# A change to a kernel

A Trainium2 kernel in raw Bass. Each change is traced through the code before it is run; then its result is given, and at the end why.

## The inputs

From the reference program:

~~~python
kernel_name = 'mk_rec_standalone_d1_rec_r8_0dc4d7'
~~~

The reference program's inputs, by name, type and shape:

~~~text
r_x_idx: int32 [2048, 26]
L0_rec_embed_table: float32 [26, 12500, 16]
L0_rec_w1_table: float32 [26, 12500]
L0_rec_w1_bias: float32 [1]
L0_rec_mlp_w1: float32 [416, 400]
L0_rec_mlp_b1: float32 [400]
L0_rec_mlp_w2: float32 [400, 400]
L0_rec_mlp_b2: float32 [400]
L0_rec_mlp_w3: float32 [400, 1]
L0_rec_mlp_b3: float32 [1]
L0_rec_cin_w0: float32 [128, 26, 26]
L0_rec_cin_w1: float32 [128, 128, 26]
L0_rec_cin_w2: float32 [128, 128, 26]
L0_rec_lin_w: float32 [384, 1]
L0_rec_lin_b: float32 [1]
~~~

## The kernel

This version passes the check below. Parts that the changes do not touch are left out, as marked.

~~~python
from contextlib import ExitStack
import numpy as np
import concourse.bass as bass
# ... lines 4 to 9 stand in the diff
AX = mybir.AxisListType
P = 128
BANK = 512
QUAD = BANK // P
GROUPS = (9, 9, 8)
LOOKS = 4
FIRST_LOOK = 3
LEAD = 2
EARLY = 18
COLS = 98
WIDE = 26
SHARES = 4
def look_tables():
    rows = np.arange(P)[:, None] + P * np.arange(SHARES)[None, :]
    return rows.astype(np.float32), np.broadcast_to(np.arange(WIDE, dtype=np.float32), (P, WIDE))
# ... lines 25 to 69 left out
def deepfm_cin_kernel(nc, x_idx, rows, w1_bias, mlp_w1, mlp_b1, mlp_w2, mlp_b2, mlp_w3, mlp_b3,
                      cin_w0, cin_w1, cin_w2, lin_w, lin_b, out):
    N, F = x_idx.shape
    R = rows.shape[1]
    D = R - 1
    V = rows.shape[0] // F
    K = cin_w0.shape[0]
    H = mlp_w1.shape[1]
    T = N // P
    HALF = F // 2
    N1, N2, N3 = GROUPS
    F2, F3 = N1, N1 + N2
    NW = sum(n * (n + 1) // 2 for n in GROUPS)
    ROW1 = NW
    NROW = NW + 1
    ORD = [N1 * N1, N2 * N2, N3 * N3]
    X12, X13, X23 = N1 * N2, N1 * N3, N2 * N3
    NX_ = X12 + X13 + X23
    WO = [0, ORD[0], ORD[0] + ORD[1]]
    XO = sum(ORD)
    LINO = XO + NX_
    NCOL = LINO + F
    NC = 3
    LIN = 96
    CK = [P, P, LIN + F]
    NQ = 4
    NU = NQ * NC
    NX = 2
    NPROD = NX + NU
    RING = 3
    C8 = D // 2
    XR = 2 * F
    ONE = XR
    LO = 64
    XK = LO + XR
    HR = H - 3 * P
    REST = LO + HR + 1
    HALF_P = P // 2
    LAST = V - COLS * (P - 1)
    YCOL = BANK - T
    assert COLS * P >= V > COLS * (P - 1) and WIDE * SHARES >= COLS and WIDE * R <= YCOL and K * F <= 2 * COLS * R
    assert K == P and XR < LO and NROW < P and NX_ - P - 1 == LIN and D == 16 and N % P == 0 and F == sum(GROUPS) and X12 <= P
    with ExitStack() as ctx:
        def sb(name, shape, dt=F32):
            return ctx.enter_context(nc.sbuf_tensor(name, shape, dt))
        def psum(name):
            return ctx.enter_context(nc.psum_tensor(name, [P, BANK], F32))
        def sem(name):
            return ctx.enter_context(nc.semaphore(name))
# ... lines 119 to 131 left out
        EMB = 3
        emb = [sb(f"emb{t}", [P, F, R]) for t in range(EMB)]
        by_pos = sb("by_pos", [P, D, F])
        xt = [sb(f"xt{b}", [P, C8, P], F32R) for b in range(2)]
# ... lines 136 to 139 left out
        left = room_a[:, 0:2 * BANK].rearrange("p (q n) -> p q n", q=2)
        folded = room_a[:, 2 * BANK:2 * BANK + P]
        sums = sb("sums", [P, 3 * BANK])
        acc = [sums[:, q * BANK:(q + 1) * BANK] for q in range(2)]
        prod_sum = sums[:, 2 * BANK:3 * BANK]
# ... lines 145 to 160 left out
        LW = COLS * R
        w1_space = sb("w1_space", [P, 2 * LW])
        w1 = w1_space[:, 0:K * F].rearrange("p (k f) -> p k f", f=F)
        m1_space = sb("m1_space", [P, 2 * LW])
        m1_raw = m1_space[:, 0:C8 * H].rearrange("p (c h) -> p c h", h=H)
# ... lines 166 to 170 left out
        look_v = sb("look_v", [P, T, LOOKS])
        look_row = sb("look_row", [P, T, LOOKS])
        look_col = sb("look_col", [P, T, LOOKS])
# ... lines 174 to 182 stand in the diff
        m_lin2 = sb("m_lin2", [P, F + 1])
        b_a = room_a[:, F * F:].rearrange("p (f g) -> p f g", g=F + 1)
# ... lines 185 to 200 stand in the diff
        by_row = sb("by_row", [P, 6, P])
        zw_hi = sb("zw_hi", [P, NC, P], F32R)
        zw_lo = sb("zw_lo", [P, NC, P], F32R)
        zt_hi = sb("zt_hi", [P, 2, LO + XR + LO], F32R)
        zt_lo = sb("zt_lo", [P, 2, LO + XR + LO], F32R)
        m1_hi = sb("m1_hi", [P, C8, H], F32R)
        m1_lo = sb("m1_lo", [P, C8 // 2, H], F32R)
        x_two = sb("x_two", [P, C8 // 2, P], F32R)
        m2_raw = w2_space[:, 0:4 * H].rearrange("p (c h) -> p c h", h=H)
# ... lines 210 to 224 left out
        y = sb("y", [P, T])
        ones = sb("ones", [P, 1])
# ... lines 227 to 233 stand in the diff
        ps_mlp = psum("ps_mlp")
        ps_y = psum("ps_y")
        idx0_in, idx_in, ix_step, ix_ready = sem("idx0_in"), sem("idx_in"), sem("ix_step"), sem("ix_ready")
        base_ready, tables_in, pick_in = sem("base_ready"), sem("tables_in"), sem("pick_in")
# ... lines 238 to 244 stand in the diff
        t_copied = sem("t_copied")
        y_blocks, yl_block, s_blocks = sem("y_blocks"), sem("yl_block"), sem("s_blocks")
        y_copied, y_stored = sem("y_copied"), [sem(f"y_stored{n}") for n in range(7)]
# ... lines 248 to 252 left out
        zt_hi_ready, zt_lo_ready = sem("zt_hi_ready"), sem("zt_lo_ready")
        m1_hi_ready, m2_hi_ready = sem("m1_hi_ready"), sem("m2_hi_ready")
        m1_lo_ready, m2_lo_ready, bias_ready = sem("m1_lo_ready"), sem("m2_lo_ready"), sem("bias_ready")
        look_zeroed, look_in, look_step = sem("look_zeroed"), [sem(f"look_in{i}") for i in range(LOOKS)], sem("look_step")
# ... lines 257 to 260 left out
        look_masked, looked = sem("look_masked"), sem("looked")
        gathered = [sem(f"gathered{t}") for t in range(T)]
        gathered_late = sem("gathered_late")
        by_pos_ready = sem("by_pos_ready")
# ... lines 265 to 269 left out
        quad_done, q_bank_free = sem("quad_done"), sem("q_bank_free")
        third_done, prod_ready, y_done = sem("third_done"), sem("prod_ready"), sem("y_done")
        tri_prod, tri_added, prod_added, folds = sem("tri_prod"), sem("tri_added"), sem("prod_added"), sem("folds")
# ... lines 273 to 275 left out
        h2_done, mlp_done, row_sums = sem("h2_done"), sem("mlp_done"), sem("row_sums")
# ... lines 277 to 283 left out
        def looks(t):
# ... lines 285 to 298 stand in the diff
            name, g, c0, col, ab, n_b, n_c, n_d = BLOCKS[n]
            n_a, here = GROUPS[g], {"y12": y12, "y13": y13, "y23": y23}[name]
            run = n_c * n_d
            order = [[run, n_a], [n_a * run, n_b]] if ab else [[run, n_b * n_a]]
            eng.dma_start(bass.AP(y_dram[n].tensor, y_dram[n].offset, order + [[1, run]]),
                          here[:, c0:c0 + run]).then_inc(y_stored[n], 16)
        def move(eng, n):
            name, g, c0, col, ab, n_b, n_c, n_d = BLOCKS[n]
            n_a = GROUPS[g]
            eng.wait_ge(y_stored[n], 16)
# ... lines 309 to 311 left out
        def move_lin(eng, g, col, n, row, offset, st_a):
            n_a = GROUPS[g]
# ... lines 314 to 323 stand in the diff
            sp.dma_start(idx_raw[:, 0:1, :], by_tile[:, 0:1, :]).then_inc(idx0_in, 16)
            sp.dma_start(idx_raw[:, 1:T, :], by_tile[:, 1:T, :]).then_inc(idx_in, 16)
            for h in range(2):
                ls = slice(HALF_P * h, HALF_P * (h + 1))
                sp.dma_start(w2[0:HALF_P, ls], cin_w2[0:HALF_P, ls]).then_inc(w2_in[h], 16)
            sp.wait_ge(w2_in[0], 16 * 2)
# ... lines 330 to 343 stand in the diff
            sp.wait_ge(moved_zeroed, 1)
            move(sp, 0)
            move(sp, 1)
            sp.wait_ge(y_stored[6], 16)
# ... lines 348 to 357 left out
            sp.wait_ge(look_zeroed, 1)
            for i in range(LOOKS):
                if i == 2:
                    sp.wait_ge(m2_zeroed, 1)
                    sp.dma_start(m2_raw[:, 0:3, :], mlp_w2[0:3 * P, :].rearrange("(c k) h -> k c h", k=P)).then_inc(m2_in, 16)
                    for r in (0, 32, LO):
                        sp.dma_start(m2_raw[r:r + HR, 3, :], mlp_w2[3 * P:H, :]).then_inc(m2_in, 16)
# ... lines 365 to 370 stand in the diff
                        "(p c) r -> p (c r)", c=COLS)).then_inc(look_in[i], 16)
# ... lines 372 to 383 stand in the diff
            sp.wait_ge(out_stored, 16)
# ... lines 385 to 401 left out
        def across(mat, g, h, width, swapped=False):
# ... lines 403 to 408 left out
        def _(act):
# ... lines 410 to 412 left out
            for h in range(2):
                ls = slice(HALF_P * h, HALF_P * (h + 1))
                act.dma_start(w2[HALF_P:P, ls], cin_w2[HALF_P:P, ls]).then_inc(w2_in[h], 16)
            act.wait_ge(w2_in[0], 16 * 2)
            for h in range(2):
                ls = slice(HALF_P * h, HALF_P * (h + 1))
# ... lines 419 to 437 stand in the diff
                               within(w0, g, F), ACT.Copy).then_inc(ap_ready, 1)
            def sum_first(t):
                act.activation(first_all[:], emb[t % EMB][:, :, D], ACT.Copy,
                               accum_out=first[:, t:t + 1]).then_inc(row_sums, 1)
            def copy_last_early():
                act.wait_ge(gathered[T - 1], 16 * EARLY)
                act.wait_ge(looked, look_no(T - 1, LOOKS))
                for fs in (slice(0, EARLY), slice(F - LOOKS, F)):
                    act.activation(by_pos[:, :, fs], emb[(T - 1) % EMB][:, fs, 0:D].rearrange("p f d -> p d f"), ACT.Copy)
            def copy_last_late():
                fs = slice(EARLY, F - LOOKS)
# ... lines 449 to 462 stand in the diff
                act.activation(xt[t % 2][0:XR, 4 * h:4 * h + 4, :], ps, ACT.Copy).then_inc(hi_ready, 1)
            def x_pairs(t):
                act.activation(x_two[0:XR], xt[t % 2][0:XR, 0:C8:2, :].bitcast(F32), ACT.Copy)
                act.activation(x_two[LO:XK], xt[t % 2][0:XR, 1:C8:2, :].bitcast(F32), ACT.Copy).then_inc(x_two_ready, 1)
            def x_full(t, h):
                act.wait_ge(lo_ready, x_no(t, h) + 1)
                act.activation(x32[t % 2][LO * h:LO * h + XR],
                               ps_s[x_no(t, h) % RING][0:XR, :].rearrange("p (c n) -> p c n", c=4),
                               ACT.Copy).then_inc(x32_ready, 1)
            def square(t, u):
                q, c = divmod(u, NC)
                ps, k = ps_s[s_no(t, u) % RING], (P, P, LIN)[c]
                act.wait_ge(filled, s_no(t, u) + 1)
                act.activation(z_hi[0:k, c, :], ps[0:k, :], ACT.Square)
                if c == 2:
                    act.activation(z_hi[LIN:LIN + F, c, :], ps[LIN:LIN + F, :], ACT.Copy)
                if c == 0:
                    if NQ * t + q >= 2:
                        act.wait_ge(prod_ready, NQ * t + q - 1)
                    act.activation(left[0:k, q % 2, :], ps[0:k, :], ACT.Square)
                act.activation(ps[0:k, :], ps[0:k, :], ACT.Square).then_inc(hi_ready, 1)
# ... lines 484 to 491 left out
            def hidden1_high(t):
                act.wait_ge(h1t_done, t + 1)
                act.activation(h1t_rest[:], ps_mlp[0:REST, 3 * P:BANK], ACT.Copy)
                act.activation(h1t_hi[:], ps_mlp[:, 0:3 * P].rearrange("p (c n) -> p c n", c=3),
                               ACT.Copy).then_inc(h1t_hi_ready, 1)
            def look_high(i):
                act.wait_ge(look_in[i], 48)
                act.activation(look_hi[i][:], look_raw[i][:], ACT.Copy).then_inc(look_hi_ready, 1)
            def second_high():
                act.wait_ge(m2_in, 16 * 6)
                act.activation(m2_hi[:], m2_raw[:, 0:3, :], ACT.Copy).then_inc(m2_hi_ready, 1)
# ... lines 503 to 510 stand in the diff
                        copy_last_late()
# ... lines 512 to 517 left out
                    if u == 7:
# ... lines 519 to 528 stand in the diff
                sum_first(t)
            act.wait_ge(b_done, 1)
            for h in range(2):
                act.activation(b_a[:, HALF * h:HALF * (h + 1), :],
                               ps_q[h][:, 0:HALF * (F + 1)].rearrange("p (f g) -> p f g", g=F + 1),
                               ACT.Copy).then_inc(b_copied, 1)
# ... lines 535 to 542 left out
            act.activation(y13, ps_y[0:X13, 0:X13 + X23], ACT.Copy).then_inc(y_copied, 1)
            act.activation(y23, ps_y[0:X23, X13 + X23:X13 + 2 * X23], ACT.Copy).then_inc(y_copied, 1)
            act.wait_ge(yl_block, 1)
            act.activation(yl, ps_s[2][0:F, 0:2 * NX_], ACT.Copy).then_inc(y_copied, 1)
            act.wait_ge(y_copied, 4)
            act.dma_start(yl_dram, yl).then_inc(y_stored[6], 16)
# ... lines 549 to 555 stand in the diff
            act.wait_ge(y_stored[6], 16)
            move_lin(act, 1, 0, N1, F2, NX_, N1)
            move_lin(act, 1, F3, N3, F2, X12 + X13, N3)
            move(act, 4)
            move_lin(act, 2, 0, N1, F3, NX_ + X12, N1)
            move_lin(act, 2, F2, N2, F3, NX_ + X12 + X13, N2)
            x_high(0, 0)
# ... lines 563 to 570 stand in the diff
                act.activation(by_row[0:k, n, 0:w], by_row_ps(n)[0:k, 0:w], ACT.Copy).then_inc(by_row_copied, 1)
            for c, k in ((1, P), (2, LIN)):
                act.activation(zw_hi[0:k, c, 0:NROW], by_row_ps(c + 3)[0:k, 0:NROW], ACT.Copy,
                               scale=0.5).then_inc(zw_hi_ready, 1)
            act.wait_ge(t_step, 2)
            act.wait_ge(const_ready, CONSTS)
# ... lines 577 to 594 left out
        def _(dve):
# ... lines 596 to 629 left out
            dve.scalar_tensor_tensor(look_key[:], look_share[:], float(P), look_row[:], ALU.mult,
# ... lines 631 to 660 stand in the diff
                                  across(w0, g, h, F), across(w0, g, h, F, True), ALU.add).then_inc(ap_ready, 1)
# ... lines 662 to 674 left out
            def times_left(t, q):
                dve.wait_ge(quad_done, NQ * t + q + 1)
                ps = ps_q[q % 2][0:NROW, :]
                dve.tensor_tensor(ps if q else acc[0][0:NROW, :], ps, left[0:NROW, q % 2, :],
                                  ALU.mult).then_inc(prod_ready, 1)
                if q == 0:
                    dve.nop().then_inc(q_bank_free, 1)
            def sum_of(q):
                return acc[q % 2] if q < NQ - 1 else prod_sum
            def add_product(t, q):
                dve.wait_ge(prod_ready, NQ * t + q + 1)
                if q == 3:
                    dve.wait_ge(tri_added, t + 1)
                    dve.wait_ge(q_bank_free, NQ * t + q)
                    if t:
                        dve.wait_ge(folds, t)
                dve.tensor_tensor(sum_of(q)[0:NROW, :], ps_q[q % 2][0:NROW, :], acc[(q - 1) % 2][0:NROW, :],
                                  ALU.add).then_inc(q_bank_free, 1)
# ... lines 693 to 701 left out
            def fold(t):
                dve.wait_ge(q_bank_free, NQ * t + NQ)
                if t:
                    dve.wait_ge(y_done, t)
                dve.tensor_reduce(folded[0:NROW, :], prod_sum[0:NROW, :].rearrange("p (j n) -> p n j", j=QUAD), AX.X,
                                  ALU.add).then_inc(folds, 1)
# ... lines 708 to 713 left out
            def hidden2(t):
                dve.wait_ge(h2_done, t + 1)
                dve.scalar_tensor_tensor(h2w3, ps_mlp[:, 0:H], 0.0, w3_all[:], ALU.max, ALU.mult,
                                         accum_out=mlp_out[:, t:t + 1]).then_inc(mlp_done, 1)
            def tile(t):
                for u in range(NC, NU):
# ... lines 720 to 731 left out
                    if looks(t + LEAD):
                        if u in PICKED:
# ... lines 734 to 739 stand in the diff
                times_third(t - 1)
                add_third(t - 1)
                add_product(t - 1, NQ - 1)
# ... lines 743 to 746 left out
                for u in range(NC):
# ... lines 748 to 759 stand in the diff
                fold(t - 1)
                hidden2(t - 1)
                z_low(t, 2)
            def second_low():
                dve.wait_ge(m2_hi_ready, 2)
                dve.tensor_tensor(m2_lo[:], m2_raw[:, 0:3, :], m2_hi[:].bitcast(F32), ALU.subtract).then_inc(m2_lo_ready, 1)
# ... lines 766 to 771 left out
            def keys_to_one_hot(t, i):
                if i == 0:
                    dve.wait_ge(keys_in[t % 2], 16 * ((t - FIRST_LOOK) // 2 + 1))
                n = look_no(t, i)
                if n >= 2:
                    dve.wait_ge(rows_out, n - 1)
                dve.tensor_tensor(one_hot[n % 2][:], key_row[t % 2][:, i:i + 1, :].to_broadcast([P, SHARES, P]),
                                  share_row.unsqueeze(2).to_broadcast([P, SHARES, P]),
                                  ALU.is_equal).then_inc(one_hot_ready, 1)
            def pick_row(t, i):
                n = look_no(t, i)
                dve.wait_ge(rows_out, n + 1)
                if t >= EMB:
                    dve.wait_ge(by_pos_ready, 2 * (t - EMB + 1))
                    dve.wait_ge(row_sums, t - EMB + 1)
                by_place = ps_y[:, 0:WIDE * R].rearrange("p (c r) -> p c r", r=R)
                dve.scalar_tensor_tensor(by_place, place.unsqueeze(2).to_broadcast([P, WIDE, R]),
                                         look_place[:, t, i:i + 1], by_place, ALU.is_equal,
                                         ALU.mult).then_inc(look_masked, 1)
                dve.wait_ge(look_masked, n + 1)
                dve.tensor_reduce(emb[t % EMB][:, F - LOOKS + i, :], by_place.rearrange("p c r -> p r c"), AX.X,
                                  ALU.add).then_inc(looked, 1)
            dve.wait_ge(b_copied, 2)
            for g, h, c, n in ACROSS:
# ... lines 796 to 810 stand in the diff
                dve.tensor_tensor(total[0:ORD[g], g, :], ps[0:ORD[g], 0:NCOL], moved[0:ORD[g], g, :],
# ... lines 812 to 816 left out
            dve.wait_ge(const_ready, CONSTS)
# ... lines 818 to 834 stand in the diff
                                         ALU.subtract).then_inc(zw_lo_ready, 1)
            for e in range(2):
                c = LO + F * e + F3
                dve.wait_ge(zt_hi_ready, e + 1)
                dve.scalar_tensor_tensor(zt_lo[0:X12, e, c:c + N3], t_pad[:, LIN + F3:LIN + F], 0.5,
                                         zt_hi[0:X12, e, c:c + N3].bitcast(F32), ALU.mult,
                                         ALU.subtract).then_inc(zt_lo_ready, 1)
            dve.wait_ge(zw_hi_ready, 3)
            dve.tensor_tensor(zw_lo[LIN:LIN + F, 2, 0:NW], ps_q[0][LIN:LIN + F, 0:NW],
                              zw_hi[LIN:LIN + F, 2, 0:NW].bitcast(F32), ALU.subtract).then_inc(zw_lo_ready, 1)
            z_low(0, 0)
            z_low(0, 1)
            dve.wait_ge(zw_hi_ready, 4)
# ... lines 848 to 853 stand in the diff
                    start_tile(t + 1)
                elif t + 1 < T:
# ... lines 856 to 858 left out
            dve.wait_ge(mlp_done, T)
            dve.wait_ge(bias_ready, 1)
            dve.scalar_tensor_tensor(partial[:], mlp_out[:], bias[:, 0:1], first[:], ALU.add,
# ... lines 862 to 870 stand in the diff
        @block.tensor
        def _(pe):
# ... lines 873 to 889 stand in the diff
            pe.transpose(ps_s[0][0:T * LOOKS, 0:P], look_key[:].rearrange("p t i -> p (t i)"), ident).then_inc(keys_out, 1)
# ... lines 891 to 905 left out
            for c, n, m in ((X1, N1, N2), (X2, N1, N3), (X3, N2, N3)):
                o = NX_ + c - XO
                mm = pe.matmul(ps_s[2][0:F, o:o + n * m].rearrange("p (b a) -> p b a", a=n), bp[:, LINO:NCOL],
# ... lines 909 to 921 left out
            def x_half(t, h):
                ps = ring_bank(x_no(t, h))
                pe.wait_ge(by_pos_ready, 2 * t + h + 1)
                for c in range(4):
                    d = 2 * (4 * h + c)
                    mm = pe.transpose(ps[0:XR, c * P:(c + 1) * P],
                                      by_pos[:, d:d + 2, :].rearrange("p d f -> p (d f)"), ident)
                mm.then_inc(filled, 1)
            def picked(t, u):
                q, c = divmod(u, NC)
                h, e = divmod(q, 2)
                ps = ring_bank(s_no(t, u))
                if u in (1, 2):
                    pe.wait_ge(x32_ready, 2 * t + u)
                if c == 0:
                    pe.wait_ge(lo_ready, x_no(t, h) + 1)
                pe.matmul(ps[0:CK[c], :], pick[:, e, c * P:c * P + CK[c]], xt[t % 2][:, 4 * h:4 * h + 4, :],
                          start=True, stop=True).then_inc(filled, 1)
            def main(t, u):
# ... lines 941 to 952 left out
                mm = pe.matmul(ps, hi_w, hi_x, start=False, stop=(c == NC - 1))
                if c == 1:
# ... lines 955 to 959 left out
                    mt = pe.matmul(ps_t[0:XK, :], zt_hi[:, e, w], hi_x, start=False, stop=(q == NQ - 1))
                    if q == NQ - 1:
                        mt.then_inc(third_done, 1)
# ... lines 963 to 977 stand in the diff
                pe.wait_ge(lo_ready, x_no(t, 1) + 1)
                for c in range(C8):
                    pe.matmul(ps_mlp[:, 0:H], x[0:XK, c, :], m1_hi[0:XK, c, :], start=(c == 0), stop=False)
                pe.wait_ge(x_two_ready, t + 1)
                for c in range(C8 // 2):
                    mm = pe.matmul(ps_mlp[:, 0:H], x_two[0:XK, c, :], m1_lo[0:XK, c, :], start=False,
                                   stop=(c == C8 // 2 - 1))
                mm.then_inc(h1_done, 1)
            def hidden1_transposed(t):
                pe.wait_ge(h1_ready, t + 1)
                for c, k in ((0, P), (1, P), (2, P), (3, REST)):
                    mm = pe.transpose(ps_mlp[0:k, c * P:(c + 1) * P], h1[:, c * P:c * P + k], ident)
                mm.then_inc(h1t_done, 1)
            def hidden2(t):
                if t == 0:
                    pe.wait_ge(m2_hi_ready, 2)
                    pe.wait_ge(m2_lo_ready, 2)
                pe.wait_ge(h1t_lo_ready, t + 1)
                for c in range(3):
                    pe.matmul(ps_mlp[:, 0:H], h1t_lo[:, c, :], m2_hi[:, c, :], start=(c == 0), stop=False)
                    pe.matmul(ps_mlp[:, 0:H], h1t_hi[:, c, :], m2_lo[:, c, :], start=False, stop=False)
                    pe.matmul(ps_mlp[:, 0:H], h1t_hi[:, c, :], m2_hi[:, c, :], start=False, stop=False)
                mm = pe.matmul(ps_mlp[:, 0:H], h1t_rest[:], m2_rest[:], start=False, stop=True)
                mm.then_inc(h2_done, 1)
            def look_rows(t, i):
# ... lines 1003 to 1008 left out
                for j in range(SHARES):
# ... lines 1010 to 1012 left out
                    mm = pe.matmul(o, one_hot[n % 2][:, j, :], look_lo[i][:, ws], start=False, stop=(j == SHARES - 1))
# ... lines 1014 to 1020 left out
            for n, col, k in blocks:
                if n != 3:
                    o, j = by_row_ps(n)[0:k, ROW1:NROW], n if n < 3 else n - 1
                    pe.matmul(o, ap_[:, col:col + k], lin[:, 0:1], start=(n % 4 == 0), stop=False)
                    pe.matmul(o, ident[0:k, 0:k], fm[0:k, j:j + 1], start=False, stop=False)
# ... lines 1026 to 1031 stand in the diff
                    mm = pe.matmul(by_row_ps(n)[0:k, 0:NW], total[0:ORD[g], g, col:col + k], to_sq[0:ORD[g], g, 0:NW],
                                   start=False, stop=(g == 2 and n in (1, 4)))
            mm.then_inc(by_row_done, 1)
# ... lines 1035 to 1041 left out
            pe.matmul(zlin, t_pad[:], cross_sq[0:X12, 0, 0:NW], start=False, stop=True).then_inc(zlin_done, 1)
            za = ps_t[:, 0:NROW]
            for g in range(3):
                pe.matmul(za, to_sq[0:ORD[g], g, :], by_row[0:ORD[g], g, 0:NROW], start=(g == 0), stop=False)
# ... lines 1046 to 1063 stand in the diff
                        hidden2(t)
# ... lines 1065 to 1088 stand in the diff
    from concourse.bass_utils import run_bass_kernel_spmd
    nc = bacc.Bacc("TRN2", target_bir_lowering=False, num_devices=1)
    emb = np.ascontiguousarray(inputs["L0_rec_embed_table"])
# ... lines 1092 to 1098 left out
    w1 = arrays["mlp_w1"]
# ... lines 1100 to 1104 left out
~~~

## The check

Each version is built for the chip and then run in the instruction-level simulator with its race detector on. The run must end, and the outputs must be finite and agree with the reference within bounds. A version can fail by a data race, a semaphore race, a deadlock, NaN or inf, wrong values, a read of memory that it has not written, or a refusal by the build. The simulator fills memory that was never written with NaN and refuses most reads of bytes that still belong to an earlier tile. The race detector takes semaphore waits and drains, with what follows from them, as order. Queue order serves between TensorE's matmuls and transposes, except in the row-tile case below; on another engine it does not order a compute instruction's write after an earlier compute instruction's read, whatever the distance. It also counts as data races, when nothing orders them, two engines on one PSUM bank and 32-partition quadrant, reads included; two matmuls from different row tiles of one tiling mode into one bank and quadrant; and two Pool instructions in which different Q7 cores both read or both write the same 16 partitions, the cores being counted from each operand's start partition. A wait on an engine's compute instruction covers its earlier compute instructions. Most reads of SBUF or PSUM bytes last written under another tensor's name are refused, padding included.

## Change 1, to the kernel above

~~~diff
--- before.py
+++ after.py
@@ -4,6 +4,7 @@
 from concourse import mybir
 F32 = mybir.dt.float32
 F32R = mybir.dt.float32r
+F16 = mybir.dt.float16
 I32 = mybir.dt.int32
 ALU = mybir.AluOpType
 ACT = mybir.ActivationFunctionType
@@ -174,9 +175,8 @@
         look_share = sb("look_share", [P, T, LOOKS])
         look_key = sb("look_key", [P, T, LOOKS])
         look_place = sb("look_place", [P, T, LOOKS])
-        room_b = sb("room_b", [P, 8 * P])
-        key_row = [room_b[:, b * LOOKS * P:(b + 1) * LOOKS * P].rearrange("p (i n) -> p i n", i=LOOKS) for b in range(2)]
-        key_t = sb("key_t", [T * LOOKS, P])
+        key_row = [sb(f"key_row{b}", [P, LOOKS, P], F16) for b in range(2)]
+        key_t = sb("key_t", [T * LOOKS, P], F16)
         one_hot = [sb(f"one_hot{b}", [P, SHARES, P], F32R) for b in range(2)]
         w2 = sb("w2", [P, K, F])
         lin = sb("lin", [P, 3])
@@ -185,16 +185,14 @@
         assert LINO + NCOL <= 3 * BANK
         ap_ = sums[:, 0:LINO]
         bp = sums[:, LINO:LINO + NCOL]
-        y12 = room_b[0:X12, 0:NX_]
-        y13 = room_b[0:X13, NX_:NX_ + X13 + X23]
-        y23 = room_b[0:X23, NX_ + X13 + X23:NX_ + X13 + 2 * X23]
-        yl = room_b[0:F, 8 * P - 2 * NX_:8 * P]
+        y12 = m1_space[0:X12, 0:NX_]
+        y13 = m1_space[0:X13, NX_:NX_ + X13 + X23]
+        y23 = m1_space[0:X23, NX_ + X13 + X23:NX_ + X13 + 2 * X23]
+        yl = m1_space[0:F, LW:LW + 2 * NX_]
         t_moved = sb("t_moved", [X12, 2, N3])
         t_own = sb("t_own", [X12, N3])
         t_part = sb("t_part", [X12, N3])
         t_pad = sb("t_pad", [X12, LIN + F])
-        w2_turn = m1_space[:, 0:K * F].rearrange("p (f k) -> p f k", k=K)
-        w1_turn = w2[:].rearrange("p k f -> p (k f)").rearrange("p (f k) -> p f k", k=K)
         w2_space = w2[:].rearrange("p k f -> p (k f)")
         moved = w2_space[:, 0:3 * NCOL].rearrange("p (g c) -> p g c", g=3)
         total = w2_space[:, 3 * NCOL:6 * NCOL].rearrange("p (g c) -> p g c", g=3)
@@ -227,7 +225,7 @@
         y_dram = [nc.dram_tensor(f"y{n}_scratch", (BLOCKS[n][5] * GROUPS[BLOCKS[n][1]] * BLOCKS[n][6] * BLOCKS[n][7],),
                                  F32).ap() for n in range(len(BLOCKS))]
         yl_dram = nc.dram_tensor("yl_scratch", (F, 2 * NX_), F32).ap()
-        key_dram = nc.dram_tensor("key_scratch", (T * LOOKS, P), F32).ap()
+        key_dram = nc.dram_tensor("key_scratch", (T * LOOKS, P), F16).ap()
         ps_s = [psum(f"ps_s{c}") for c in range(RING)]
         ps_t = psum("ps_t")
         ps_q = [psum("ps_q0"), psum("ps_q1")]
@@ -238,7 +236,6 @@
         m2_zeroed, m1_lo_zeroed = sem("m2_zeroed"), sem("m1_lo_zeroed")
         m1_zeroed, const_ready, moved_zeroed = sem("m1_zeroed"), sem("const_ready"), sem("moved_zeroed")
         w2_in, w1_in, w0_in = [sem(f"w2_in{h}") for h in range(2)], [sem(f"w1_in{h}") for h in range(2)], sem("w0_in")
-        w2_turned, w1_turned = [sem(f"w2_turned{h}") for h in range(2)], [sem(f"w1_turned{h}") for h in range(2)]
         lin_in, m1_in, m2_in, small_in = sem("lin_in"), sem("m1_in"), sem("m2_in"), sem("small_in")
         m_done, m_copied, b_done, b_copied = sem("m_done"), sem("m_copied"), sem("b_done"), sem("b_copied")
         ap_ready, bp_ready = sem("ap_ready"), sem("bp_ready")
@@ -285,14 +282,16 @@
             return LOOKS if FIRST_LOOK <= t < T else 0
         def look_no(t, i):
             return LOOKS * (t - FIRST_LOOK) + i
-        def looked_during(t):
-            return LOOKS * max(0, min(t + LEAD, T - 1) - FIRST_LOOK + 1)
+        def looked_by(t):
+            if looks(t + LEAD):
+                return look_no(t + LEAD, 1)
+            return 0 if t + LEAD < FIRST_LOOK else look_no(T - 1, LOOKS)
         LOOK_SPLIT = {3: 0, 5: 1, 7: 2, 9: 3}
-        KEYS = {3: 0, 5: 1, 8: 2, 10: 3}
-        ROWS = {3: 0, 6: 1, 8: 2, 11: 3}
-        PICKED = {6: 0, 9: 1, 11: 2}
+        ROWS = {0: 0, 3: 1, 6: 2, 9: 3}
+        KEYS = {4: 1, 7: 2, 10: 3}
+        PICKED = {3: 0, 6: 1, 9: 2}
         CONSTS = 15
-        WARM = 28
+        WARM, WARM_FIRST, WARM_LAST = 8, 6, (20, 8, 8)
         MOVES = [3 + 2, 2 + 2, 1 + 2]
         block = ctx.enter_context(nc.Block())
         def leave(eng, n):
@@ -314,10 +313,6 @@
             eng.dma_start(moved[0:n_a * n_a, g, LINO + col:LINO + col + n],
                           bass.AP(yl_dram.tensor, yl_dram.offset + row * 2 * NX_ + offset,
                                   [[st_a, n_a], [2 * NX_, n_a], [1, n]])).then_inc(moved_in[g], 16)
-        def turning(mat, h, e):
-            return mat[:, HALF_P * h:HALF_P * (h + 1), HALF * e:HALF * (e + 1)].rearrange("p k f -> p f k")
-        def turned(mat, h, e):
-            return mat[:, HALF * e:HALF * (e + 1), HALF_P * h:HALF_P * (h + 1)]
         @block.sync
         def _(sp):
             by_tile = x_idx.rearrange("(p t) f -> p t f", t=T)
@@ -330,14 +325,13 @@
             for h in range(2):
                 ls = slice(HALF_P * h, HALF_P * (h + 1))
                 sp.dma_start(w1[0:HALF_P, ls], cin_w1[0:HALF_P, ls]).then_inc(w1_in[h], 16)
+                if h == 0:
+                    sp.wait_ge(m1_zeroed, 1)
+                    sp.dma_start(m1_raw[0:XR, :, :], mlp_w1.rearrange("(c k) h -> k c h", k=XR)).then_inc(m1_in, 16)
+                    sp.dma_start(m1_raw[ONE:ONE + 1, C8 - 2, :], mlp_b1.rearrange("(o h) -> o h", o=1)).then_inc(m1_in, 16)
             sp.dma_start(w0, cin_w0).then_inc(w0_in, 16)
             sp.dma_start(tables[:], tables_dram).then_inc(tables_in, 16)
             sp.dma_start(pick[:].rearrange("p e c -> p (e c)").bitcast(F32), pick_dram).then_inc(pick_in, 16)
-            sp.wait_ge(m1_zeroed, 1)
-            by_pair = mlp_w1.rearrange("(c k) h -> k c h", k=XR)
-            sp.dma_start(m1_raw[0:XR, :, :], by_pair).then_inc(m1_in, 16)
-            sp.dma_start(m1_raw[LO:XK, :, :], by_pair).then_inc(m1_in, 16)
-            sp.dma_start(m1_raw[ONE:ONE + 1, C8 - 2, :], mlp_b1.rearrange("(o h) -> o h", o=1)).then_inc(m1_in, 16)
             for n, copies in enumerate((1, 1, 1, 2, 2, 3)):
                 sp.wait_ge(y_copied, copies)
                 leave(sp, n)
@@ -365,6 +359,8 @@
                     for r in (32, LO):
                         sp.dma_start(m2_raw[r + HR:r + HR + 1, 3, :], mlp_b2.rearrange("(o h) -> o h", o=1)).then_inc(m2_in, 16)
                     sp.wait_ge(look_zeroed, 2)
+                    for n in range(3, 6):
+                        sp.wait_ge(y_stored[n], 16)
                 at = (F - LOOKS + i) * V
                 for r, r_end in ((0, 112), (112, P - 1)):
                     sp.dma_start(look_raw[i][r:r_end, :], rows[at + r * COLS:at + r_end * COLS, :].rearrange(
@@ -372,12 +368,10 @@
                 sp.dma_start(look_raw[i][P - 1:P, 0:LAST * R], rows[at + (P - 1) * COLS:at + V, :].rearrange(
                     "(p c) r -> p (c r)", c=LAST)).then_inc(look_in[i], 16)
             sp.wait_ge(keys_stored, 16)
-            for n in range(3, 6):
-                sp.wait_ge(y_stored[n], 16)
             for t in range(FIRST_LOOK, T):
                 if t >= FIRST_LOOK + 2:
                     sp.wait_ge(one_hot_ready, look_no(t - 2, LOOKS))
-                sp.dma_start(key_row[t % 2], key_dram[LOOKS * t:LOOKS * (t + 1), :].partition_broadcast(P)
+                sp.dma_start(key_row[t % 2][:], key_dram[LOOKS * t:LOOKS * (t + 1), :].partition_broadcast(P)
                              ).then_inc(keys_in[t % 2], 16)
             sp.wait_ge(y_ready, 1)
             sp.dma_start(out.rearrange("(p t) o -> p (t o)", t=T), y[:]).then_inc(out_stored, 16)
@@ -419,19 +413,14 @@
                 act.dma_start(w1[HALF_P:P, ls], cin_w1[HALF_P:P, ls]).then_inc(w1_in[h], 16)
             act.wait_ge(lin_in, 16 * 3)
             act.activation(m_lin2[:, F:F + 1], lin[:, 1:2], ACT.Copy).then_inc(m_copied, 1)
-            for h in range(2):
-                act.wait_ge(w2_in[h], 16 * 2)
-                act.activation(turned(w2_turn, h, 0), turning(w2[:], h, 0), ACT.Copy).then_inc(w2_turned[h], 1)
             act.wait_ge(m_done, 1)
             act.activation(m_lin2[:, 0:F], ps_y[:, 0:F], ACT.Copy).then_inc(m_copied, 1)
-            for h in range(2):
-                act.wait_ge(w2_turned[h], 2)
-            for h in range(2):
-                act.wait_ge(w1_in[h], 16 * 2)
-                act.activation(turned(w1_turn, h, 0), turning(w1, h, 0), ACT.Copy).then_inc(w1_turned[h], 1)
             act.dma_start(w3_all[:], mlp_w3.rearrange("h o -> (o h)").partition_broadcast(P)).then_inc(small_in, 16)
             for c, v in enumerate((w1_bias, mlp_b3, lin_b)):
                 act.dma_start(bias3[:, c:c + 1], v.partition_broadcast(P)).then_inc(small_in, 16)
+            act.wait_ge(m1_in, 16 * 2)
+            act.activation(m1_hi[0:LO], m1_raw[0:LO], ACT.Copy).then_inc(m1_hi_ready, 1)
+            act.activation(m1_hi[LO:XK], m1_raw[0:XR], ACT.Copy).then_inc(m1_hi_ready, 1)
             act.wait_ge(w0_in, 16)
             for g in range(3):
                 act.activation(ap_[:, WO[g]:WO[g] + ORD[g]].rearrange("p (i j) -> p i j", j=GROUPS[g]),
@@ -449,14 +438,14 @@
                 act.wait_ge(gathered_late, 16 * (F - LOOKS - EARLY))
                 act.activation(by_pos[:, :, fs], emb[(T - 1) % EMB][:, fs, 0:D].rearrange("p f d -> p d f"),
                                ACT.Copy).then_inc(by_pos_ready, 2)
-            def copy_by_position(t):
-                act.wait_ge(gathered[t], 16 * (F - looks(t)))
-                if looks(t):
-                    act.wait_ge(looked, look_no(t, LOOKS))
-                for h in range(2):
-                    act.activation(by_pos[:, 8 * h:8 * h + 8, :],
-                                   emb[t % EMB][:, :, 8 * h:8 * h + 8].rearrange("p f d -> p d f"),
-                                   ACT.Copy).then_inc(by_pos_ready, 1)
+            def copy_by_position(t, h):
+                if h == 0:
+                    act.wait_ge(gathered[t], 16 * (F - looks(t)))
+                    if looks(t):
+                        act.wait_ge(looked, look_no(t, LOOKS))
+                act.activation(by_pos[:, 8 * h:8 * h + 8, :],
+                               emb[t % EMB][:, :, 8 * h:8 * h + 8].rearrange("p f d -> p d f"),
+                               ACT.Copy).then_inc(by_pos_ready, 1)
             def x_high(t, h):
                 act.wait_ge(filled, x_no(t, h) + 1)
                 ps = ps_s[x_no(t, h) % RING][0:XR, :].rearrange("p (c n) -> p c n", c=4)
@@ -503,8 +492,8 @@
                 act.activation(m2_rest[:], m2_raw[0:REST, 3, :], ACT.Copy).then_inc(m2_hi_ready, 1)
             def tile(t):
                 for u in range(NC, NU):
-                    if u == NU - 1 and t + 1 < T - 1:
-                        copy_by_position(t + 1)
+                    if u >= NU - 2 and t + 1 < T - 1:
+                        copy_by_position(t + 1, u - (NU - 2))
                     square(t, u)
                     if u == NU - 1 and t + 1 == T - 1:
                         copy_last_early()
@@ -519,10 +508,16 @@
                         hidden1_high(t)
             def start_tile(t):
                 x_high(t, 0)
-                x_high(t, 1)
-                square(t, 0)
-                x_full(t, 0)
-                x_full(t, 1)
+                if t < T - 1:
+                    x_full(t, 0)
+                    x_high(t, 1)
+                    x_full(t, 1)
+                    square(t, 0)
+                else:
+                    x_high(t, 1)
+                    x_full(t, 0)
+                    square(t, 0)
+                    x_full(t, 1)
                 square(t, 1)
                 square(t, 2)
                 x_pairs(t)
@@ -549,7 +544,8 @@
             act.activation(t_own[:], ps_y[0:X12, BANK - N3:BANK], ACT.Copy).then_inc(t_copied, 1)
             act.wait_ge(keys_out, 1)
             act.activation(key_t[:], ps_s[0][0:T * LOOKS, 0:P], ACT.Copy).then_inc(keys_copied, 1)
-            copy_by_position(0)
+            copy_by_position(0, 0)
+            copy_by_position(0, 1)
             act.wait_ge(moved_zeroed, 1)
             move(act, 3)
             move(act, 5)
@@ -563,8 +559,6 @@
             x_high(0, 1)
             x_full(0, 0)
             x_full(0, 1)
-            act.wait_ge(m1_in, 16 * 3)
-            act.activation(m1_hi[0:XK], m1_raw[0:XK], ACT.Copy).then_inc(m1_hi_ready, 1)
             act.wait_ge(by_row_done, 1)
             for n, k in enumerate(ORD + [F, P, NX_ - P]):
                 w = NW if n == 3 else NROW
@@ -631,30 +625,33 @@
                                      ALU.add).then_inc(look_step, 1)
             dve.scalar_tensor_tensor(look_place[:], look_share[:], -float(WIDE), look_col[:], ALU.mult,
                                      ALU.add).then_inc(look_step, 1)
-            def turn(here, raw, in_sem, out_sem, h):
-                dve.wait_ge(in_sem[h], 16 * 2)
-                dve.tensor_scalar(turned(here, h, 1), turning(raw, h, 1), 1.0, None, ALU.mult).then_inc(out_sem[h], 1)
+            dve.memset(m1_raw[32:LO], 0.0).then_inc(m1_zeroed, 1)
             dve.memset(ones[:], 1.0).then_inc(const_ready, 1)
             dve.memset(x_two[32:LO].bitcast(F32), 1.0).then_inc(const_ready, 1)
-            turn(w2_turn, w2[:], w2_in, w2_turned, 0)
-            dve.memset(xt[0][32:LO].bitcast(F32), 1.0).then_inc(const_ready, 1)
-            dve.memset(xt[0][96:P].bitcast(F32), 0.0).then_inc(const_ready, 1)
-            turn(w2_turn, w2[:], w2_in, w2_turned, 1)
             for b in range(2):
+                dve.memset(xt[b][32:LO].bitcast(F32), 1.0).then_inc(const_ready, 1)
+                dve.memset(xt[b][96:P].bitcast(F32), 0.0).then_inc(const_ready, 1)
                 dve.memset(x32[b][32:LO], 0.0).then_inc(const_ready, 1)
             dve.memset(h1[:, 3 * P + HR:], 0.0).then_inc(h1_zeroed, 1)
             dve.wait_ge(h1_zeroed, 1)
             for r in (32, LO):
                 c = 3 * P + r + HR
                 dve.memset(h1[:, c:c + 1], 1.0).then_inc(const_ready, 1)
-            for h in range(2):
-                dve.wait_ge(w2_turned[h], 2)
-            turn(w1_turn, w1, w1_in, w1_turned, 0)
             dve.memset(t_pad[:], 0.0).then_inc(const_ready, 1)
-            dve.memset(xt[1][32:LO].bitcast(F32), 1.0).then_inc(const_ready, 1)
-            turn(w1_turn, w1, w1_in, w1_turned, 1)
+            dve.memset(zw_hi[:].bitcast(F32), 0.0).then_inc(const_ready, 1)
+            dve.memset(zt_hi[:].bitcast(F32), 0.0).then_inc(const_ready, 1)
+            dve.memset(zw_lo[:].bitcast(F32), 0.0).then_inc(const_ready, 1)
+            dve.memset(zt_lo[:].bitcast(F32), 0.0).then_inc(const_ready, 1)
+            dve.memset(m1_lo[32:LO].bitcast(F32), 0.0).then_inc(m1_lo_zeroed, 1)
             dve.wait_ge(m_done, 1)
-            dve.memset(m1_raw[32:LO], 0.0).then_inc(m1_zeroed, 1)
+            dve.memset(moved, 0.0).then_inc(moved_zeroed, 1)
+            dve.wait_ge(m1_hi_ready, 1)
+            dve.wait_ge(m1_lo_zeroed, 1)
+            dve.tensor_tensor(m1_lo[0:ONE + 1], m1_raw[0:ONE + 1, 0:C8:2, :], m1_hi[0:ONE + 1, 0:C8:2, :].bitcast(F32),
+                              ALU.subtract).then_inc(m1_lo_ready, 1)
+            dve.wait_ge(m1_hi_ready, 2)
+            dve.tensor_tensor(m1_lo[LO:XK], m1_raw[0:XR, 1:C8:2, :], m1_hi[0:XR, 1:C8:2, :].bitcast(F32),
+                              ALU.subtract).then_inc(m1_lo_ready, 1)
             dve.wait_ge(w0_in, 16)
             for g, h, c, n in ACROSS:
                 dve.tensor_tensor(ap_[:, XO + c:XO + c + n].rearrange("p (i j) -> p i j", j=GROUPS[h]),
@@ -734,6 +731,8 @@
                             pick_row(t + LEAD, PICKED[u])
                         if u in KEYS:
                             keys_to_one_hot(t + LEAD, KEYS[u])
+                    if u == NU - 1 and looks(t + 1 + LEAD):
+                        keys_to_one_hot(t + 1 + LEAD, 0)
             def start_last():
                 t = T - 1
                 times_left(t - 1, NQ - 1)
@@ -748,12 +747,12 @@
                     z_low(t, u)
             def start_tile(t):
                 x_low(t, 0)
+                if looks(t - 1 + LEAD):
+                    pick_row(t - 1 + LEAD, LOOKS - 1)
                 x_low(t, 1)
                 times_left(t - 1, NQ - 1)
                 times_third(t - 1)
                 add_third(t - 1)
-                if looks(t - 1 + LEAD):
-                    pick_row(t - 1 + LEAD, LOOKS - 1)
                 z_low(t, 0)
                 add_product(t - 1, NQ - 1)
                 z_low(t, 1)
@@ -796,15 +795,9 @@
                 dve.tensor_tensor(bp[:, XO + c:XO + c + n].rearrange("p (i j) -> p i j", j=GROUPS[h]),
                                   across(b_a, g, h, F + 1), across(b_a, g, h, F + 1, True),
                                   ALU.add).then_inc(bp_ready, 1)
-            dve.memset(moved, 0.0).then_inc(moved_zeroed, 1)
-            dve.memset(zw_hi[:].bitcast(F32), 0.0).then_inc(const_ready, 1)
-            dve.memset(zt_hi[:].bitcast(F32), 0.0).then_inc(const_ready, 1)
-            dve.memset(zw_lo[:].bitcast(F32), 0.0).then_inc(const_ready, 1)
-            dve.memset(zt_lo[:].bitcast(F32), 0.0).then_inc(const_ready, 1)
-            dve.memset(xt[1][96:P].bitcast(F32), 0.0).then_inc(const_ready, 1)
-            dve.memset(w1_space[96:P, :].rearrange("p (i w) -> p i w", w=LW)[:, :, LAST * R:LW],
-                       0.0).then_inc(look_zeroed, 1)
-            dve.memset(m1_lo[32:LO].bitcast(F32), 0.0).then_inc(m1_lo_zeroed, 1)
+            for space in (w1_space, m1_space):
+                dve.memset(space[96:P, :].rearrange("p (i w) -> p i w", w=LW)[:, :, LAST * R:LW],
+                           0.0).then_inc(look_zeroed, 1)
             dve.wait_ge(s_blocks, 1)
             for g, ps in enumerate((ps_q[0], ps_q[1], ps_t)):
                 dve.wait_ge(moved_in[g], 16 * MOVES[g])
@@ -818,17 +811,7 @@
             dve.tensor_tensor(t_pad[:, LIN + F3:LIN + F], t_part[:], t_moved[:, 1, :], ALU.add).then_inc(t_step, 1)
             x_low(0, 0)
             x_low(0, 1)
-            dve.wait_ge(m1_hi_ready, 1)
-            dve.wait_ge(m1_lo_zeroed, 1)
-            dve.tensor_tensor(m1_lo[0:ONE + 1], m1_raw[0:ONE + 1, 0:C8:2, :], m1_hi[0:ONE + 1, 0:C8:2, :].bitcast(F32),
-                              ALU.subtract)
-            dve.tensor_tensor(m1_lo[LO:XK], m1_raw[LO:XK, 1:C8:2, :], m1_hi[LO:XK, 1:C8:2, :].bitcast(F32),
-                              ALU.subtract).then_inc(m1_lo_ready, 1)
-            dve.wait_ge(m1_lo_ready, 1)
-            dve.memset(m1_space[96:P, :].rearrange("p (i w) -> p i w", w=LW)[:, :, LAST * R:LW],
-                       0.0).then_inc(look_zeroed, 1)
             dve.wait_ge(zw_hi_ready, 2)
-            dve.memset(m2_raw[0:96, 3, :], 0.0).then_inc(m2_zeroed, 1)
             for c, k in ((1, P), (2, LIN)):
                 dve.scalar_tensor_tensor(zw_lo[0:k, c, 0:NROW], by_row_ps(c + 3)[0:k, 0:NROW], 0.5,
                                          zw_hi[0:k, c, 0:NROW].bitcast(F32), ALU.mult,
@@ -848,6 +831,7 @@
             dve.tensor_tensor(zw_lo[:, 0, 0:NROW], ps_t[:, 0:NROW], zw_hi[:, 0, 0:NROW].bitcast(F32),
                               ALU.subtract).then_inc(zw_lo_ready, 1)
             z_low(0, 2)
+            dve.memset(m2_raw[0:96, 3, :], 0.0).then_inc(m2_zeroed, 1)
             for t in range(T):
                 tile(t)
                 if t + 1 < T - 1:
@@ -862,9 +846,10 @@
                                      ALU.add).then_inc(partial_ready, 1)
             times_third(T - 1)
             add_third(T - 1)
-            times_left(T - 1, NQ - 1)
-            add_product(T - 1, NQ - 1)
-            fold(T - 1)
+            dve.wait_ge(quad_done, NQ * T)
+            dve.wait_ge(folds, T - 1)
+            dve.tensor_tensor(prod_sum[0:NROW, :], ps_q[(NQ - 1) % 2][0:NROW, :], left[0:NROW, (NQ - 1) % 2, :],
+                              ALU.mult).then_inc(prod_ready, 1)
             dve.wait_ge(partial_ready, 1)
             dve.wait_ge(y_done, T)
             dve.tensor_tensor(y[:], ps_y[:, YCOL:YCOL + T], partial[:], ALU.add).then_inc(y_ready, 1)
@@ -873,17 +858,17 @@
             pe.wait_ge(lin_in, 16 * 3)
             for h in range(2):
                 ls = slice(HALF_P * h, HALF_P * (h + 1))
-                pe.wait_ge(w2_turned[h], 2)
+                pe.wait_ge(w2_in[h], 16 * 2)
                 for g in range(F):
-                    mm = pe.matmul(ps_y[ls, g:g + 1], w2_turn[:, g, ls], lin[:, 2:3], start=True, stop=True)
+                    mm = pe.matmul(ps_y[ls, g:g + 1], w2[:, ls, g], lin[:, 2:3], start=True, stop=True)
             mm.then_inc(m_done, 1)
             pe.wait_ge(m_copied, 2)
             for h in range(2):
                 ls = slice(HALF_P * h, HALF_P * (h + 1))
-                pe.wait_ge(w1_turned[h], 2)
+                pe.wait_ge(w1_in[h], 16 * 2)
                 for f in range(F):
                     c = (f % HALF) * (F + 1)
-                    mm = pe.matmul(ps_q[f // HALF][ls, c:c + F + 1], w1_turn[:, f, ls], m_lin2[:], start=True, stop=True)
+                    mm = pe.matmul(ps_q[f // HALF][ls, c:c + F + 1], w1[:, ls, f], m_lin2[:], start=True, stop=True)
             mm.then_inc(b_done, 1)
             pe.wait_ge(tables_in, 16)
             pe.wait_ge(look_step, 10)
@@ -963,15 +948,30 @@
                 if c == NC - 1:
                     mm.then_inc(quad_done, 1)
             def sum_products(t):
-                if looked_during(t):
-                    pe.wait_ge(looked, looked_during(t))
+                if looked_by(t + 1):
+                    pe.wait_ge(looked, looked_by(t + 1))
                 pe.wait_ge(folds, t + 1)
                 pe.matmul(ps_y[:, YCOL + t:YCOL + t + 1], folded[0:NROW, :], ones[0:NROW, :],
                           start=True, stop=True).then_inc(y_done, 1)
+            def sum_last():
+                t = T - 1
+                pe.wait_ge(looked, look_no(T - 1, LOOKS))
+                pe.wait_ge(tri_added, T)
+                parts = [(mat, j) for mat in (acc[(NQ - 2) % 2], prod_sum) for j in range(QUAD)]
+                for n, (mat, j) in enumerate(parts):
+                    if n == QUAD:
+                        pe.wait_ge(prod_ready, NQ * T)
+                    mm = pe.matmul(ps_y[:, YCOL + t:YCOL + t + 1], mat[0:NROW, j * P:(j + 1) * P], ones[0:NROW, :],
+                                   start=(n == 0), stop=(n == 2 * QUAD - 1))
+                mm.then_inc(y_done, 1)
+            def keep_warm(ps, times):
+                for n in range(times):
+                    pe.matmul(ps[:, 0:2 * (XK + LO)], zw_hi[:, 0, :], zt_hi[:].rearrange("p e c -> p (e c)"),
+                              start=True, stop=True)
             def hidden1(t):
                 if t == 0:
-                    pe.wait_ge(m1_hi_ready, 1)
-                    pe.wait_ge(m1_lo_ready, 1)
+                    pe.wait_ge(m1_hi_ready, 2)
+                    pe.wait_ge(m1_lo_ready, 2)
                 if t:
                     pe.wait_ge(mlp_done, t)
                 x = xt[t % 2]
@@ -1026,6 +1026,7 @@
             for n in range(WARM):
                 pe.matmul(ps_s[2][:, 0:2 * (XK + LO)], zw_hi[:, 0, :], zt_hi[:].rearrange("p e c -> p (e c)"),
                           start=True, stop=True)
+            keep_warm(ps_s[2], WARM)
             for g in range(3):
                 pe.wait_ge(total_ready, g + 1)
                 for n, col, k in (blocks[0], blocks[3], blocks[2], blocks[1], blocks[5], blocks[4]):
@@ -1046,18 +1047,21 @@
             pe.matmul(za, cross_sq[:, 0, :], by_row[:, 4, 0:NROW], start=False, stop=False)
             pe.matmul(za, cross_sq[0:NX_ - P, 1, :], by_row[0:NX_ - P, 5, 0:NROW], start=False,
                       stop=True).then_inc(za_done, 1)
+            keep_warm(ps_mlp, WARM_FIRST)
             pe.wait_ge(zw_lo_ready, 4)
             pe.wait_ge(zt_lo_ready, 2)
             for t in range(T):
                 after = t + 1 if t + 1 < T else None
                 for u in range(NU):
+                    if after is not None and after < T - 1 and u in (9, 10):
+                        x_half(after, u - 9)
                     main(t, u)
                     if u + NC < NU:
                         picked(t, u + NC)
-                    if u == 1 and 0 < t < T - 1:
-                        sum_products(t - 1)
                     if u == 2:
                         hidden1(t)
+                    if u == 3 and t:
+                        sum_products(t - 1)
                     if u == 4:
                         hidden1_transposed(t)
                     if u == 8 and after is None:
@@ -1065,24 +1069,24 @@
                     if looks(t + LEAD):
                         if u in ROWS:
                             look_rows(t + LEAD, ROWS[u])
-                    if after is not None and after < T - 1:
-                        if u == 9:
-                            x_half(after, 0)
-                        if u == 10:
-                            x_half(after, 1)
                 if after is None:
-                    sum_products(t)
-                else:
-                    if after == T - 1:
-                        hidden2(t)
-                        sum_products(t)
-                        x_half(after, 0)
-                        x_half(after, 1)
+                    sum_last()
+                elif after < T - 1:
                     picked(after, 0)
-                    if after < T - 1:
-                        hidden2(t)
+                    hidden2(t)
                     picked(after, 1)
                     picked(after, 2)
+                else:
+                    hidden2(t)
+                    pe.wait_ge(mlp_done, T - 1)
+                    keep_warm(ps_mlp, WARM_LAST[0])
+                    x_half(after, 0)
+                    x_half(after, 1)
+                    keep_warm(ps_mlp, WARM_LAST[1])
+                    picked(after, 0)
+                    picked(after, 1)
+                    picked(after, 2)
+                    keep_warm(ps_mlp, WARM_LAST[2])
 def kernel(**inputs):
     import numpy as np
     import concourse.bacc as bacc
~~~

### Trace

1. Hunks in order.
- F16 is added. `key_row`, `key_t` and `key_dram` become fp16, and `room_b` goes.
- `y12`, `y13`, `y23` and `yl` move into `m1_space`. `w2_turn`, `w1_turn` and their semaphores go.
- `looked_by`, `ROWS`, `KEYS`, `PICKED` and the WARM constants change.
- SP loads `m1_raw` earlier with two DMAs instead of three, and waits for `y_stored[3..5]` before look 2.
- ACT drops the turns, makes `m1_hi` early in two pieces, splits `copy_by_position`, and reorders `start_tile`.
- DVE moves its memsets and `m1_lo` early, moves `m2_zeroed` late, moves keys and picks, and ends with one product into `prod_sum`.
- PE reads `w2[:, ls, g]` and `w1[:, ls, f]` directly, and gains `sum_last` and `keep_warm` on `ps_s[2]` and `ps_mlp`. `x_half` and `sum_products` move.

2. Does fp16 lose key values? Keys compare with `rows + P*share`, at most 511. Fp16 is exact to 2048, and `key_t`, `key_dram` and `key_row` share one dtype, so the DMAs do not cast. Every use of the three names printed agrees.

3. Do the y tiles collide with `m1_raw`? With F=26, `NX_` = 81+72+72 = 225. `y12` is rows 0..80, columns 0..224; `y13` is 225..368; `y23` is 369..440. `yl` starts at LW = 98*17 = 1666. All overlap `m1_raw`. Its last reader is the DVE subtract into `m1_lo`, issued before every `ap_ready` and `bp_ready` increment. The y products use `bp`, and the ACT copies wait for PE's block semaphores. A wait on a DVE instruction covers its earlier ones, so the chain through `bp_ready` holds as far as it is printed.

4. Are looks 2 and 3 loaded over y bytes still being stored? `sp.wait_ge(y_stored[n], 16)` for n in 3..5 now stands before that DMA. `move(sp, 0)`, `move(sp, 1)` and the wait on `y_stored[6]` cover others; `y_stored[2]` lies in left-out lines or none. The `look_zeroed` memset touches rows 96..127, while y rows end at 80 and `m1_raw` rows at 63. It is disjoint.

5. Is `m1_hi` complete? The memset covers rows 32..63, then SP waits `m1_zeroed` 1 and loads rows 0..51 and row 52 of chunk 6. Two DMAs give 32, matching `16 * 2`. ACT reads rows 0..63, then rows 0..51 into 64..115. `m1_lo` takes even chunks on rows 0..52, zeros below 64, and odd chunks on 64..115. Chunk 6 is even, so the bias residual is kept. PE waits 2 and 2.

6. Direct stationary reads: `w2_turn[:, g, k]` equalled `w2[:, k, g]`, so the values stay. Waits on `w2_in[h]` and `w1_in[h]` at 32 cover both halves. `moved` is zeroed over `w2` after `m_done`, whose matmuls are the printed `w2` readers. The `w1_space` memset follows `b_copied` 2, which follows `b_done`.

7. Count of `const_ready`: ones 1, x_two 2, the b loop 3+3 gives 8, h1 columns 10, t_pad 11, and zw_hi, zt_hi, zw_lo, zt_lo 15. It equals `CONSTS = 15`.

8. `m2_raw[0:96, 3, :]` covers columns 1200..1599 of `w2_space` if H is 400, overlapping `moved` and `total`. It now runs after `z_low(0, 2)`, past `zw_hi_ready`, which ACT gives after `by_row_done`. It is later than before and still in front of tile 0.

9. First warm block: `keep_warm(ps_s[2], WARM)` follows the retained WARM loop. Both read `zw_hi[:, 0, :]` and `zt_hi`, and write only the bank that loop already used. They stand before the by_row matmuls, and ACT writes `zw_hi` only after `act.wait_ge(by_row_done, 1)`. PE's completion of by_row covers the warm reads. Ordered.

10. Second warm block. PE, contiguous lines: the last `za` matmul with `.then_inc(za_done, 1)`, then `keep_warm(ps_mlp, WARM_FIRST)`, then `pe.wait_ge(zw_lo_ready, 4)`. Six matmuls read `zw_hi[:, 0, :]`, all 128 columns, and all of `zt_hi`. Who writes `zw_hi[:, 0, 0:NROW]`? DVE later computes `zw_lo[:, 0, 0:NROW]` as `ps_t[:, 0:NROW]` minus `zw_hi[:, 0, 0:NROW]` after `zw_hi_ready` 4. `za` is `ps_t[:, 0:NROW]`, so the high part is a copy of `za`, made after `za_done`. NROW = 45+45+36+1 = 127, so its columns lie inside those the warm matmuls read.

11. Could something order that write after the six reads? `keep_warm` increments nothing. `za_done` sits on the matmul before them, so a wait on it does not cover them. The next PE increment comes after `zw_lo_ready` 4, which itself needs `zw_hi_ready` 4, the very write in question. A wait by the writer on any later PE increment would be a cycle. In the other direction, PE has no wait between `za_done` and the reads. The writing line is left out, yet no placement of it after `za_done` is ordered with the reads. Reads by PE and a write by another engine on the same SBUF bytes stand unordered. The `zt_hi` writes after `t_step` 2 look exposed to the same reads.

12. Numeric effect: `ps_mlp` holds junk that `hidden1(0)` overwrites with `start=(c == 0)`, so values would stay right. The fault is the race itself.

13. Do the later changes hang? `keys_to_one_hot(3, 0)` runs at u=11 of tile 0, and `look_rows(3, 0)` at u=0 of tile 1. The pick of look 0 is at DVE u=3. `sum_products(0)` at PE u=3 waits `looked_by(1)` = `look_no(3, 1)` = 1, which that pick gives, and its needs were issued at PE u=0. `pe.wait_ge(mlp_done, T - 1)` before `x_half` needs DVE's `hidden2(T-2)` ahead of x work of the last tile; four lines of `start_last` are left out there, exactly room for it. The later warm blocks read weights that no printed line rewrites by then.

14. `sum_last` reads `acc[0]` (sum of q=2) and `prod_sum`, after `tri_added` T and `prod_ready` 4T; the first four parts come before the `prod_ready` wait and take `acc[0]`. DVE's `folds` wait guards `prod_sum`. Nothing there is met before set-up.

15. Weighing: the `zw_hi` conflict in step 11 happens in set-up, on every schedule, before tile 0. The possible hang in step 13 is later and unproven. The forecast is that the race detector reports PE's warm matmul read of `zw_hi[:, 0, :]` against the copy of `za` into it.

Verdict before the run: it fails with a data race (chance of passing: 5 in 100).

### Result

The version failed with a data race.

~~~text
RaceCondition: Single-core race (core 0)
READ(zt_hi) without proper synchronization with prior op WRITE(zt_hi) which is Activation instruction #53, but this READ is only synchronized with Activation instructions through #50.
Prior Instruction I-1346 : ACT Activation wait:S[const_ready]>=15 out=[dt.float32r@zt_hi_set+82:[[360, 81], [1, 8]]] in=[dt.float32@t_pad_set+114:[[122, 81], [1, 8]], 0, 0.5, 0] func=ActivationFunctionType.Copy  update:S[zt_hi_ready]++1
Current Instruction I-4144 :  PE Matmult out=[dt.float32@ps_mlp_set:[[512, 128], [1, 360]]] in=[dt.float32r@zt_hi_set:[[360, 128], [1, 360]], dt.float32r@zw_hi_set:[[384, 128], [1, 128]]] start_tensor_calc=True stop_tensor_calc=True tile_size=(128, 128) tile_position=(0, 0) 
~~~

## Trying a fix

Step 11 found this fault and named `zt_hi` as exposed too. I-4144 is a `WARM_FIRST` matmul. I-1346 is Activation #53, writing `zt_hi` from column 82 = `LO + F3`; PE is covered through #50 only. The reads need the existing `zw_lo_ready` and `zt_lo_ready` waits first.

~~~diff
--- before.py
+++ after.py
@@ -1048,7 +1048,7 @@
             pe.matmul(za, cross_sq[0:NX_ - P, 1, :], by_row[0:NX_ - P, 5, 0:NROW], start=False,
                       stop=True).then_inc(za_done, 1)
-            keep_warm(ps_mlp, WARM_FIRST)
             pe.wait_ge(zw_lo_ready, 4)
             pe.wait_ge(zt_lo_ready, 2)
+            keep_warm(ps_mlp, WARM_FIRST)
             for t in range(T):
                 after = t + 1 if t + 1 < T else None
~~~

DVE passes `zw_hi_ready` 4 before the fourth `zw_lo_ready` and `zt_hi_ready` 2 before the second `zt_lo_ready`, so both waits carry ACT's weight writes to the warm reads. No count changes and no new wait can hang. `hidden1(0)` still overwrites `ps_mlp` later. The remaining risk is a hidden second fault in the moved looks, the last tile's partly printed start, or the stores from `m1_space`. Chance of passing: 82 in 100.

The patched version passed the check.

The run confirms that ordering the warm reads behind the weight writes ends the race and that no second fault was hidden; it was not run on a chip. The patch cures the fault for the check and keeps all the warm matmuls. It gives up their overlap with DVE's low-part subtracts, which the reads do not need. Waits on `zw_hi_ready` 4 and `zt_hi_ready` 2 before the call would likely keep more of it.

## Why change 1 failed

By the check's rule, a read on one engine and a write of the same bytes on another must be ordered one way or the other by semaphore waits or drains, whether or not the result is used. Before the change, no warm matmul stood after `za_done`. The older WARM loop reads the same bytes in front of the matmul that increments `by_row_done`, and ACT's later copies into them follow `act.wait_ge(by_row_done, 1)`.

A chip's values would not suffer by the code (not run): the product is discarded, since `hidden1(0)` begins `ps_mlp[:, 0:H]` with `start=(c == 0)`, and a read does not alter the weights.

On a chip. Only the checker objects to this; by the code and the pages no harm to the result on a chip follows (not run).

The trace in hindsight. The forecast before the first run was right, and step 11 decided it. Step 15 expected a report on `zw_hi[:, 0, :]`; the message names `zt_hi`, which step 11 had added as exposed.

Step 3 says "issued before every `ap_ready` and `bp_ready` increment"; ACT also increments `ap_ready`, not ordered behind DVE's subtract. The `bp_ready` increments printed are DVE's and do follow it.

The writer of `zw_hi[:, 0, 0:NROW]` in step 10 and `hidden2` in step 13's `start_last` rested on left-out lines; step 8 assumed H is 400. The patched version keeps the order of step 13 and passed, so its possible hang is settled. Its warm call stands after `zw_lo_ready` 4, which follows `zw_hi_ready` 4, so the `zw_hi` conflict is closed too.

To carry over. When dummy matmuls are added to keep TensorE busy, check at each call site that waits or drains order their reads with every write of the operands, earlier or later, even though their result is thrown away.
